# A change to a kernel

A Trainium2 kernel in raw Bass. Each change is traced through the code before it is run; then its result is given, and at the end why.

## The reference

~~~python
import numpy as np
import jax
import jax.numpy as jnp
def _softmax(x, axis=-1):
    return jax.nn.softmax(x, axis=axis)
def _gelu(x):
    return jax.nn.gelu(x, approximate=True)
def _silu(x):
    return jax.nn.silu(x)
def _sigmoid(x):
    return jax.nn.sigmoid(x)
def _layernorm(x, axis=-1, eps=1e-05):
    m = jnp.mean(x, axis=axis, keepdims=True)
    v = jnp.var(x, axis=axis, keepdims=True)
    return (x - m) / jnp.sqrt(v + eps)
def _scatter_add(tgt, idx, src, axis=0):
    return tgt.at[idx].add(src)
def _segment_sum(src, seg, n):
    return jax.ops.segment_sum(src, seg, n)
kernel_name = 'mk_adj_resnorm_d1_adj_r2_8a946d'
def setup_inputs(seed: int=0):
    np.random.seed(seed)
    _w = jnp.asarray
    def _rec_inputs():
        import jax
        import jax.numpy as jnp
        _gk = jax.random.key(seed)
        x = -9.806e-05 + 1 * jax.random.normal(jax.random.fold_in(_gk, 1), (4096, 64), jnp.float32)
        _a = jax.random.bernoulli(jax.random.fold_in(_gk, 2), 0.00195312, (4096, 4096))
        adj = _a.astype(jnp.int32)
        return (x, adj)
    x, adj = _rec_inputs()
    def _L0_gnn_setup():
        import jax, jax.numpy as jnp
        import numpy as np
        N = 4096
        D = 64
        NEG_INF = -9000000000000000.0
        LEAKY_SLOPE = 0.01
        key = jax.random.key(seed)
        k1, k2, k3 = jax.random.split(key, 3)
        h = jax.random.normal(k1, (N, D), dtype=jnp.float32)
        adj = jax.random.randint(k2, (N, N), 0, 2, dtype=jnp.int32)
        bound = float(np.sqrt(6.0 / (2 * D + 1)))
        a = jax.random.uniform(k3, (2 * D, 1), dtype=jnp.float32, minval=-bound, maxval=bound)
        return {'h': h, 'adj': adj, 'a': a}
    _L0_gnn_all = _L0_gnn_setup()
    _L0_gnn_in = {k: v for k, v in _L0_gnn_all.items() if k in ('a',)}
    del _L0_gnn_all
    return {'x': x, 'adj': adj, 'L0_gnn_a': _L0_gnn_in['a']}
def reference(x, adj, L0_gnn_a):
    import jax
    import jax.numpy as jnp
    def _L0_gnn_ref(h, adj, a):
        import jax, jax.numpy as jnp
        import numpy as np
        N = 4096
        D = 64
        NEG_INF = -9000000000000000.0
        LEAKY_SLOPE = 0.01
        a1 = a[:D, 0]
        a2 = a[D:, 0]
        src = h @ a1
        dst = h @ a2
        e = src[:, None] + dst[None, :]
        e = jnp.where(e > 0, e, LEAKY_SLOPE * e)
        e = jnp.where(adj > 0, e, NEG_INF)
        attention = jax.nn.softmax(e, axis=1)
        h_prime = attention @ h
        return h_prime
    x = _layernorm(x + _L0_gnn_ref(x, adj, L0_gnn_a), axis=-1)
    return x
_drawn_inputs = setup_inputs
def setup_inputs(seed=0):
    import zlib
    import numpy as np
    out = dict(_drawn_inputs(seed))
    spreads = {}
    factors = {}
    for name, (base, spread) in spreads.items():
        noise = np.random.default_rng([zlib.crc32(name.encode()), seed]).standard_normal(out[name].shape)
        drawn = base * np.exp(spread * noise) if base else spread * noise
        out[name] = jnp.asarray(drawn.astype(out[name].dtype))
    for name, factor in factors.items():
        out[name] = (out[name] * factor).astype(out[name].dtype)
    return out
~~~

## The kernel

This version passes the check below. Parts that the changes do not touch are left out, as marked.

~~~python
from contextlib import ExitStack
import concourse.bass as bass
from concourse import mybir
import numpy as np
ALU = mybir.AluOpType
ACT = mybir.ActivationFunctionType
AX_X = mybir.AxisListType.X
F32 = mybir.dt.float32
F16 = mybir.dt.float16
BF16 = mybir.dt.bfloat16
FP8 = mybir.dt.float8e4
I32 = mybir.dt.int32
RMAX = bass.bass_isa.ReduceOp.max
P = 128
SLOPE = 0.01
# ... lines 16 to 22 left out
MAX_SPREAD = 9.0
MIN_X, MAX_X = 0.5, 16.0
def gat_layernorm(nc, x, adj, a, out):
    N, D = x.shape
    NB = N // P
    T = 4
    C = NB // T
    H = 2
    UW = N // H
    UB = UW // P
    U = T * H
    W = D + 1
    BANK = 512
    Q = 4
    x_b = x.rearrange("(b p) d -> p b d", p=P)
    out_b = out.rearrange("(b p) d -> p b d", p=P)
    adj_b = adj.rearrange("(b p) j -> b p j", p=P)
    a_row = a.rearrange("(a n) o -> o a n", a=2)
    a_col = a.rearrange("(a n) o -> n (a o)", a=2)
    with ExitStack() as ctx:
        def sb(name, shape, dt):
            return ctx.enter_context(nc.sbuf_tensor(name, shape, dt))
        def pb(name, shape, dt):
            return ctx.enter_context(nc.psum_tensor(name, shape, dt))
# ... lines 47 to 59 stand in the diff
        neg_half = sb("neg_half", [P, T], F32)
        xs = sb("xs", [P, NB, W], F32)
        d_all = sb("d_all", [P, N], F32)
        g = sb("g", [P, 2, NB, 2, W], F16)
        ns = sb("ns", [P, NB], F32)
# ... lines 65 to 78 stand in the diff
        spread = sb("spread", [P, 4], F32)
        e12 = sb("e12", [P, 2, NB], F32)
        u = sb("u", [P, 3, NB], F32)
        f = sb("f", [P, 2, NB], F32)
        above = sb("above", [P, T, 2 * W], F32)
        both = sb("both", [P, T, 2 * W], F32)
        total = sb("total", [P, T, W], F32)
        empty = sb("empty", [P, T], F32)
        den = sb("den", [P, T], F32)
        rden = sb("rden", [P, T], F32)
        fill = sb("fill", [P, T, D], F32)
        full = sb("full", [P, T, D], F32)
        att = sb("att", [P, T, D], F32)
        z = sb("z", [P, T, D], F32)
        zsum = sb("zsum", [P, T], F32)
        mean = sb("mean", [P, T], F32)
        zc = sb("zc", [P, T, D], F32)
        sq = sb("sq", [P, T, D], F32)
        vsum = sb("vsum", [P, T], F32)
        vmean = sb("vmean", [P, T], F32)
# ... lines 99 to 108 stand in the diff
        acc = pb("acc", [P, T, BANK], F32)
        def words(ap):
            return ap.bitcast(F32)
        def early_bank(k):
            return acc[:, k, :] if k < T else pt[:, (k - T) // 2, :].bitcast(F32)[:, (k % 2) * BANK:(k % 2 + 1) * BANK]
# ... lines 114 to 126 stand in the diff
        top_ready = sem("top_ready")
        bias_ready = sem("bias_ready")
        e_ready = sem("e_ready")
        e_scaled = sem("e_scaled")
        g32_ready = sem("g32_ready")
        ghi_ready = sem("ghi_ready")
        g_ready = sem("g_ready")
        flag_step = sem("flag_step")
        flag_ready = sem("flag_ready")
        u_step = sem("u_step")
        u_ready = sem("u_ready")
        f_ready = sem("f_ready")
        ff_ready = sem("ff_ready")
        tree_step = sem("tree_step")
# ... lines 141 to 147 stand in the diff
        transposed = sem("transposed")
        turned_ready = sem("turned_ready")
        products_done = sem("products_done")
        above_ready = sem("above_ready")
        sums_taken = sem("sums_taken")
        total_ready = sem("total_ready")
        den_step = sem("den_step")
        rden_ready = sem("rden_ready")
        rows_step = sem("rows_step")
        z_ready = sem("z_ready")
        zsum_ready = sem("zsum_ready")
        sq_ready = sem("sq_ready")
        vsum_ready = sem("vsum_ready")
# ... lines 161 to 167 stand in the diff
        gen_weights = sem("gen_weights")
        gen_turned = sem("gen_turned")
        gen_copied = sem("gen_copied")
# ... lines 171 to 176 left out
        def general(eng):
            eng.wait_ge(flag_ready, 1)
# ... lines 179 to 181 left out
        def at(c, m, back=0):
            n = c * U + (m + 1 - back)
            return None if isinstance(n, int) and n < 1 else n
        def tile(c, t):
            n = c * T + t
            return slice(n, n + 1) if isinstance(n, int) else bass.ds(n, 1)
        @block.sync
        def _(sp):
# ... lines 190 to 206 stand in the diff
                    sp.dma_start(gx, x.rearrange("(k p) d -> k p d", p=P)[k]).then_inc(gen_loaded, 16)
                def store_tile(k):
                    sp.wait_ge(gen_res, k + 1)
                    sp.dma_start(out.rearrange("(k p) d -> k p d", p=P)[k], gy[:, 3, :]).then_inc(gen_stored, 16)
                    sp.wait_ge(gen_stored, (k + 1) * 16)
                load_tile(0)
                with sp.Fori(0, NB - 1) as k:
# ... lines 214 to 217 left out
        def _(pe):
            def products_wait(c, m):
                pe.wait_ge(turned_ready, at(c, m))
                if m % H == 0:
                    pe.wait_ge(sums_taken, c * T + (m // H + 1))
            def transposes(c, m, then=None):
                c, m = unit(c, m)
                pe.wait_ge(code_ready, at(c, m))
                if at(c, m, 2) is not None:
                    pe.wait_ge(turned_ready, at(c, m, 2))
                for b in range(UB):
                    if then and b == UB - 1:
                        products_wait(*unit(*then))
                    last = nc.tensor.transpose(pt[:, m % 2, b * P:(b + 1) * P],
                                               code[:, m % CODES, b * P:(b + 1) * P], ident16[:, :])
                last.then_inc(transposed, 1)
            def products(c, m):
                t = m // H
                for b in range(UB):
                    blk = (m % H) * UB + b
                    planes = turned[:, m % TURNED, b * P:(b + 1) * P].bitcast(FP8).rearrange("p (i h) -> p h i", h=2)
                    nc.tensor.matmul(acc[:, t, 0:2 * W], planes[:, 1, :],
                                     g[:, 0, blk, :, :].rearrange("p h w -> p (h w)"),
                                     start=(blk == 0), stop=(blk == NB - 1), skip_group_check=True)
                    last = nc.tensor.matmul(acc[:, t, 2 * W:4 * W], planes[:, 0, :],
# ... lines 243 to 277 stand in the diff
                    transposes(c, m + 2, (c, m + 1))
            for m in range(U):
                products(C - 1, m)
                if m + 2 < U:
                    transposes(C - 1, m + 2, (C - 1, m + 1))
# ... lines 283 to 288 stand in the diff
                        if h >= 1:
                            pe.wait_ge(gen_copied, k * 4 + h)
                        for b in range(8):
                            last = nc.tensor.transpose(early_bank(T + b // 4)[:, (b % 4) * P:(b % 4 + 1) * P],
                                                       ge[:, (h * 8 + b) * P:(h * 8 + b + 1) * P], ident[:, :])
                        last.then_inc(gen_turned, 1)
                    pe.wait_ge(gen_copied, k * 4 + 4)
                    for b in range(NB):
                        last = nc.tensor.matmul(acc[:, 0, 0:D], gt[:, b * P:(b + 1) * P], xs[:, b, 0:D],
                                                start=(b == 0), stop=(b == NB - 1))
                    last.then_inc(gen_summed, 1)
# ... lines 300 to 327 stand in the diff
            nc.scalar.activation(f[:, 1, :], u[:, 2, :], ACT.Exp, scale=SLOPE - 1.0).then_inc(f_ready, 1)
# ... lines 329 to 347 stand in the diff
            with act.Fori(1, C - 1) as c:
                chunk(c)
            chunk(C - 1, last=True)
            with general(act):
                with act.Fori(0, NB) as k:
                    act.wait_ge(gen_masked, k + 1)
                    nc.scalar.activation(ge, ge, ACT.Exp, bias=gv[:, 2:3], scale=1.0,
# ... lines 355 to 357 left out
        def rows_out(eng, ops, c, link):
            eng.wait_ge(rden_ready, c + 1)
            link(ops.tensor_tensor(fill[:, :, :], mean_row[:, 0:D].unsqueeze(1).to_broadcast([P, T, D]),
                                   empty[:, :].unsqueeze(2).to_broadcast([P, T, D]), ALU.mult))
            link(ops.tensor_tensor(full[:, :, :], total[:, :, 0:D], fill[:, :, :], ALU.add))
            link(ops.tensor_tensor(att[:, :, :], full[:, :, :], rden[:, :].unsqueeze(2).to_broadcast([P, T, D]),
                                   ALU.mult))
            rows = slice(c * T, (c + 1) * T) if isinstance(c, int) else bass.ds(c * T, T)
            ops.tensor_tensor(z[:, :, :], att[:, :, :], xs[:, rows, 0:D], ALU.add).then_inc(z_ready, 1)
        def centre(eng, ops, c, link):
            eng.wait_ge(zsum_ready, c + 1)
            link(ops.tensor_tensor(mean[:, :], zsum[:, :], inv_d[:, :], ALU.mult))
            link(ops.tensor_tensor(zc[:, :, :], z[:, :, :], mean[:, :].unsqueeze(2).to_broadcast([P, T, D]),
                                   ALU.subtract))
            ops.tensor_tensor(sq[:, :, :], zc[:, :, :], zc[:, :, :], ALU.mult).then_inc(sq_ready, 1)
        ROWS_STEPS = 8
        @block.vector
        def _(dve):
            def threshold(c, m):
                c, m = unit(c, m)
                if at(c, m, THRS) is not None:
                    dve.wait_ge(code_ready, at(c, m, THRS))
                nc.vector.tensor_scalar(thr[:, m % THRS, :], d_all[:, (m % H) * UW:(m % H + 1) * UW],
                                        ns[:, tile(c, m // H)], BELOW, ALU.is_gt, ALU.max).then_inc(thr_ready, 1)
            def combine(c, m):
                dve.wait_ge(thr_ready, at(c, m))
                dve.wait_ge(clean_ready, at(c, m))
                if at(c, m, CODES) is not None:
                    dve.wait_ge(transposed, at(c, m, CODES))
                nc.vector.tensor_tensor(code[:, m % CODES, :], clean[:, m % CLEANS, :], thr[:, m % THRS, :],
                                        ALU.min).then_inc(code_ready, 1)
            def take_sums(c, t):
                dve.wait_ge(products_done, at(c, t * H + H - 1))
                if t == 0 and not (isinstance(c, int) and c == 0):
                    dve.wait_ge(total_ready, c)
                nc.vector.tensor_scalar(above[:, t, :], acc[:, t, 0:2 * W], ff[:, 0, tile(c, t)], None,
                                        ALU.mult).then_inc(above_ready, 1)
                dve.wait_ge(above_ready, c * T + (t + 1))
                nc.vector.scalar_tensor_tensor(out=both[:, t, :], in0=acc[:, t, 2 * W:4 * W],
                                               scalar=ff[:, 1, tile(c, t)], in1=above[:, t, :],
                                               op0=ALU.mult, op1=ALU.add).then_inc(sums_taken, 1)
            def recip_den(c):
                dve.wait_ge(total_ready, c + 1)
                nc.vector.tensor_scalar(empty[:, :], total[:, :, D], 0.0, None, ALU.is_equal).then_inc(den_step, 1)
                dve.wait_ge(den_step, c * 2 + 1)
                nc.vector.scalar_tensor_tensor(out=den[:, :], in0=empty[:, :], scalar=float(N), in1=total[:, :, D],
                                               op0=ALU.mult, op1=ALU.add).then_inc(den_step, 1)
                dve.wait_ge(den_step, c * 2 + 2)
                nc.vector.reciprocal(rden[:, :], den[:, :]).then_inc(rden_ready, 1)
            def sum_z(c):
                dve.wait_ge(z_ready, c + 1)
                nc.vector.tensor_reduce(zsum[:, :], z[:, :, :], AX_X, ALU.add).then_inc(zsum_ready, 1)
# ... lines 410 to 471 stand in the diff
                        if m == 5:
# ... lines 473 to 502 stand in the diff
                    def glink(ins):
                        chain[0] += 1
                        ins.then_inc(gen_step, 1)
                        dve.wait_ge(gen_step, k * STEPS + chain[0])
                    dve.wait_ge(gen_loaded, (k + 1) * 32)
                    glink(nc.vector.tensor_tensor(gy[:, 0, :], gx, a_rows[:, 0, :], ALU.mult))
                    glink(nc.vector.tensor_reduce(gv[:, 0:1], gy[:, 0, :], AX_X, ALU.add))
                    glink(nc.vector.tensor_scalar(gt, d_all[:, :], gv[:, 0:1], None, ALU.add))
# ... lines 511 to 518 left out
                    nc.vector.tensor_scalar(gv[:, 2:3], gv[:, 1:2], -1.0, None, ALU.mult).then_inc(gen_masked, 1)
# ... lines 520 to 529 left out
                    glink(nc.vector.tensor_scalar(gy[:, 2, :], gy[:, 1, :], gv[:, 6:7], None, ALU.add))
                    glink(nc.vector.tensor_tensor(gy[:, 0, :], gy[:, 2, :], gy[:, 2, :], ALU.mult))
                    glink(nc.vector.tensor_reduce(gv[:, 5:6], gy[:, 0, :], AX_X, ALU.add))
                    nc.vector.tensor_scalar(gv[:, 7:8], gv[:, 5:6], 1.0 / D, EPS, ALU.mult,
                                            ALU.add).then_inc(gen_var, 1)
                    dve.wait_ge(gen_dev, k + 1)
                    glink(nc.vector.reciprocal(gv[:, 9:10], gv[:, 8:9]))
                    nc.vector.tensor_scalar(gy[:, 3, :], gy[:, 2, :], gv[:, 9:10], None, ALU.mult).then_inc(gen_res, 1)
# ... lines 538 to 557 stand in the diff
            while half > 1:
                half //= 2
                pool.wait_ge(tree_step, steps)
                ins = nc.gpsimd.tensor_tensor(tree[:, 0:half, :], tree[:, 0:half, :], tree[:, half:2 * half, :],
# ... lines 562 to 569 stand in the diff
                link(nc.gpsimd.tensor_tensor(vmean[:, :], vsum[:, :], inv_d[:, :], ALU.mult))
                link(nc.gpsimd.tensor_tensor(var[:, :], vmean[:, :], eps[:, :], ALU.add))
                nc.gpsimd.tensor_tensor(rstd[:, :], var[:, :], neg_half[:, :], ALU.pow).then_inc(rstd_ready, 1)
                pool.wait_ge(rstd_ready, c + 1)
            with pool.Fori(0, C - 1) as c:
                chain = [0]
                def link(ins):
                    chain[0] += 1
                    ins.then_inc(rows_step, 1)
                    pool.wait_ge(rows_step, c * ROWS_STEPS + chain[0])
                pool.wait_ge(sums_taken, c * T + 2 * T)
                nc.gpsimd.tensor_tensor(total[:, :, :], both[:, :, 0:W], both[:, :, W:2 * W],
                                        ALU.add).then_inc(total_ready, 1)
                rows_out(pool, nc.gpsimd, c, link)
                centre(pool, nc.gpsimd, c, link)
                deviation(c, link)
                link(nc.gpsimd.tensor_tensor(res[:, :, :], zc[:, :, :],
                                             rstd[:, :].unsqueeze(2).to_broadcast([P, T, D]), ALU.mult))
# ... lines 588 to 599 stand in the diff
    from concourse import mybir as _mybir
    from concourse.bass_utils import run_bass_kernel_spmd as _run
# ... lines 602 to 612 left out
~~~

## The check

Each version is built for the chip and then run in the instruction-level simulator with its race detector on. The run must end, and the outputs must be finite and agree with the reference within bounds. A version can fail by a data race, a semaphore race, a deadlock, NaN or inf, wrong values, a read of memory that it has not written, or a refusal by the build. The simulator fills memory that was never written with NaN and refuses most reads of bytes that still belong to an earlier tile.

## Change 1, to the kernel above

~~~diff
--- before.py
+++ after.py
@@ -47,13 +47,14 @@
         def sem(name):
             return ctx.enter_context(nc.semaphore(name))
         CLEANS, THRS, CODES, TURNED = 4, 4, 2, 2
-        ring = sb("ring", [P, T, N], I32)
+        ring = sb("ring", [P, U, UW], I32)
         clean = sb("clean", [P, CLEANS, UW], BF16)
         thr = sb("thr", [P, THRS, UW], BF16)
         code = sb("code", [P, CODES, UW], BF16)
         turned = sb("turned", [P, TURNED, UW], BF16)
         ident = sb("ident", [P, P], F32)
         ident16 = sb("ident16", [P, P], BF16)
+        ident16h = sb("ident16h", [P, P], F16)
         ones = sb("ones", [P, P], F32)
         eps = sb("eps", [P, T], F32)
         inv_d = sb("inv_d", [P, T], F32)
@@ -65,14 +66,16 @@
         ff = sb("ff", [P, 2, NB], F32)
         mean_row = sb("mean_row", [P, W], F32)
         flag = sb("flag", [P, 1], I32)
-        early = sb("early", [P, 2 * NB * W], F32)
-        xt = early[0:D, 0:N]
-        g32 = early[:, :].rearrange("p (w b n) -> p w b n", w=2, n=W)
+        x16 = sb("x16", [P, NB, 2, D], F16)
+        xt16 = sb("xt16", [P, N], F16)
+        g32 = sb("g32", [P, 2, NB, W], F32)
+        prod = g32[:, :, :, 0:D]
         tree = sb("tree", [P, NB // 2, W], F32)
-        a_cols = sb("a_cols", [D, 2], F32)
         a_rows = sb("a_rows", [P, 2, D], F32)
-        a_rep = sb("a_rep", [D, P], F32)
-        sd = sb("sd", [P, NB, 2], F32)
+        a_cols = sb("a_cols", [P, 2], F32)
+        a16 = sb("a16", [P, 2], F16)
+        a_rep = sb("a_rep", [P, 2, P], F16)
+        sd = sb("sd", [P, 2, NB], F32)
         stats = sb("stats", [P, 3], F32)
         top = sb("top", [P, 3], F32)
         bias = sb("bias", [P, 2], F32)
@@ -99,10 +102,11 @@
         var = sb("var", [P, T], F32)
         rstd = sb("rstd", [P, T], F32)
         res = sb("res", [P, T, D], F32)
-        gadj = ring[:, 0, :]
-        ge = ring[:, 1, :].bitcast(F32)
-        gt = ring[:, 2, :].bitcast(F32)
+        gadj, ge, gt = (ring[:, k * H:(k + 1) * H, :].rearrange("p h w -> p (h w)") for k in range(3))
+        ge, gt = ge.bitcast(F32), gt.bitcast(F32)
         gv = sb("gv", [P, 10], F32)
+        gxt = gt[0:D, 0:BANK]
+        gen_rep = gt[0:D, BANK:BANK + P]
         gx = att[:, 0, :]
         gy = sq
         pt = pb("pt", [P, 2, 2 * UW // 2], BF16)
@@ -114,13 +118,20 @@
         x_loaded = [sem(f"x_loaded{q}") for q in range(Q)]
         a_loaded = sem("a_loaded")
         zeroed = sem("zeroed")
-        consts_ready = sem("consts_ready")
+        x_high = sem("x_high")
+        x_low = sem("x_low")
+        a16_step = sem("a16_step")
+        a_rep_ready = sem("a_rep_ready")
         x_transposed = sem("x_transposed")
         xt_copied = sem("xt_copied")
-        a_rep_ready = sem("a_rep_ready")
-        sd_summed = sem("sd_summed")
-        sd_ready = sem("sd_ready")
+        dot_d = sem("dot_d")
+        dot_s = sem("dot_s")
+        d_ready = sem("d_ready")
+        s_ready = sem("s_ready")
         ns_ready = sem("ns_ready")
+        absmax_ready = sem("absmax_ready")
+        absmax_top = sem("absmax_top")
+        consts_ready = sem("consts_ready")
         d_summed = sem("d_summed")
         d_copied = sem("d_copied")
         stats_ready = sem("stats_ready")
@@ -141,7 +152,7 @@
         tree_ready = sem("tree_ready")
         mean_summed = sem("mean_summed")
         mean_ready = sem("mean_ready")
-        tile_loaded = [sem(f"tile_loaded{t}") for t in range(T)]
+        unit_loaded = [sem(f"unit_loaded{m}") for m in range(U)]
         clean_ready = sem("clean_ready")
         thr_ready = sem("thr_ready")
         code_ready = sem("code_ready")
@@ -161,7 +172,11 @@
         rstd_ready = sem("rstd_ready")
         res_ready = sem("res_ready")
         res_stored = sem("res_stored")
+        last_var = sem("last_var")
         last_stored = sem("last_stored")
+        gen_ready = sem("gen_ready")
+        gen_xt = sem("gen_xt")
+        gen_d = sem("gen_d")
         gen_loaded = sem("gen_loaded")
         gen_step = sem("gen_step")
         gen_masked = sem("gen_masked")
@@ -190,17 +205,19 @@
             bq = NB // Q
             for q in range(Q):
                 sp.dma_start(xs[:, q * bq:(q + 1) * bq, 0:D], x_b[:, q * bq:(q + 1) * bq, :]).then_inc(x_loaded[q], 16)
-            def load(c, t):
-                sp.dma_start(ring[:, t, :], adj_b[c * T + t]).then_inc(tile_loaded[t], 16)
+            def load(c, m):
+                sp.dma_start(ring[:, m, :], adj_b[c * T + m // H, :, (m % H) * UW:(m % H + 1) * UW])\
+                    .then_inc(unit_loaded[m], 16)
+            for m in range(U):
+                load(0, m)
+            with sp.Fori(1, C) as c:
+                for m in range(U):
+                    sp.wait_ge(clean_ready, c * U + (m + 1 - U))
+                    load(c, m)
             for t in range(T):
-                load(0, t)
-            with sp.Fori(1, C) as c:
-                for t in range(T):
-                    sp.wait_ge(clean_ready, c * U + (t * H + H - U))
-                    load(c, t)
-            sp.wait_ge(res_ready, 1)
-            sp.dma_start(out_b[:, (C - 1) * T:, :], res[:, :, :]).then_inc(last_stored, 16)
-            sp.wait_ge(last_stored, 16)
+                sp.wait_ge(res_ready, t + 1)
+                sp.dma_start(out_b[:, (C - 1) * T + t, :], res[:, t, :]).then_inc(last_stored, 16)
+            sp.wait_ge(last_stored, T * 16)
             with general(sp):
                 def load_tile(k):
                     sp.dma_start(gadj, adj_b[k]).then_inc(gen_loaded, 16)
@@ -243,35 +260,30 @@
                                             g[:, 1, blk, :, :].rearrange("p h w -> p (h w)"),
                                             start=False, stop=(blk == NB - 1), skip_group_check=True)
                 last.then_inc(products_done, 1)
-            pe.wait_ge(consts_ready, 7)
-            for k in range(NB // 4):
-                if k % 2 == 0:
-                    pe.wait_ge(x_loaded[k // 2], 16)
-                for b in range(4):
-                    last = nc.tensor.transpose(early_bank(k)[0:D, b * P:(b + 1) * P], xs[:, 4 * k + b, 0:D],
-                                               ident[:, :])
+            pe.wait_ge(consts_ready, 8)
+            for q in range(Q):
+                pe.wait_ge(x_high, q + 1)
+                pe.wait_ge(x_low, q + 1)
+                for b in range(NB // Q):
+                    last = nc.tensor.transpose(early_bank(q).bitcast(F16)[:, b * P:(b + 1) * P],
+                                               x16[:, q * (NB // Q) + b, :, :].rearrange("p h d -> p (h d)"),
+                                               ident16h[:, :])
                 last.then_inc(x_transposed, 1)
-            pe.wait_ge(a_loaded, 32)
-            pe.wait_ge(xt_copied, NB // 4)
-            for b in range(NB):
-                last = nc.tensor.matmul(early_bank(0)[:, 2 * b:2 * b + 2], xt[:, b * P:(b + 1) * P], a_cols[:, :],
-                                        start=(b == 0), stop=(b == NB - 1), skip_group_check=True)
-            last.then_inc(sd_summed, 1)
-            pe.wait_ge(a_rep_ready, 1)
-            for k in range(1, N // BANK + 1):
-                if k == N // BANK:
-                    pe.wait_ge(sd_ready, 1)
-                nc.tensor.matmul(early_bank(k % 8), a_rep[:, :], xt[:, (k - 1) * BANK:k * BANK],
-                                 start=True, stop=True).then_inc(d_summed, 1)
-            pe.wait_ge(tree_ready, 1)
-            pe.wait_ge(d_copied, 1)
-            nc.tensor.matmul(early_bank(1)[:, 0:W], ones[:, :], tree[:, 0, :], start=True, stop=True)\
-                .then_inc(mean_summed, 1)
+            pe.wait_ge(a_rep_ready, 2)
+            for k in range(N // BANK):
+                pe.wait_ge(xt_copied, max(k // 2 + 1, k - 3))
+                for h in range(2):
+                    last = nc.tensor.matmul(early_bank((k + T) % 8), a_rep[:, h, :], xt16[:, k * BANK:(k + 1) * BANK],
+                                            start=(h == 0), stop=(h == 1))
+                last.then_inc(d_summed, 1)
             pe.wait_ge(d_copied, N // BANK)
             transposes(0, 0)
+            transposes(0, 1, (0, 0))
+            pe.wait_ge(tree_ready, 1)
+            nc.tensor.matmul(early_bank(T - 1)[:, 0:W], ones[:, :], tree[:, 0, :], start=True, stop=True)\
+                .then_inc(mean_summed, 1)
             pe.wait_ge(mean_ready, 1)
             pe.wait_ge(g_ready, 2)
-            transposes(0, 1, (0, 0))
             with pe.Fori(0, C - 1) as c:
                 for m in range(U):
                     products(c, m)
@@ -283,6 +295,18 @@
                 elif m + 1 < U:
                     products_wait(C - 1, m + 1)
             with general(pe):
+                pe.wait_ge(gen_ready, 1)
+                for k in range(N // BANK):
+                    if k >= 1:
+                        pe.wait_ge(gen_d, 2 * k)
+                    for b in range(4):
+                        last = nc.tensor.transpose(early_bank(T)[0:D, b * P:(b + 1) * P], xs[:, 4 * k + b, 0:D],
+                                                   ident[:, :])
+                    last.then_inc(gen_xt, 1)
+                    pe.wait_ge(gen_d, 2 * k + 1)
+                    nc.tensor.matmul(early_bank(T + 2), gen_rep[:, :], gxt[:, :], start=True, stop=True)\
+                        .then_inc(gen_xt, 1)
+                pe.wait_ge(gen_d, 2 * (N // BANK))
                 with pe.Fori(0, NB) as k:
                     pe.wait_ge(gen_weights, k + 1)
                     for h in range(4):
@@ -300,28 +324,35 @@
         @block.scalar
         def _(act):
             with nc.allow_non_contiguous_dma(reason="256 bytes of a"):
-                act.dma_start(a_cols[:, :], a_col).then_inc(a_loaded, 16)
+                act.dma_start(a_cols[0:D, :], a_col).then_inc(a_loaded, 16)
+            with nc.allow_non_contiguous_dma(reason="256 bytes of a"):
+                act.dma_start(a_cols[D:P, :], a_col).then_inc(a_loaded, 16)
             act.dma_start(a_rows[:, :, :], a_row.to_broadcast([P, 2, D])).then_inc(a_loaded, 16)
             def clean_adj(c, m):
                 c, m = unit(c, m)
-                if m % H == 0:
-                    act.wait_ge(tile_loaded[m // H], (c + 1) * 16)
+                act.wait_ge(unit_loaded[m], (c + 1) * 16)
                 if at(c, m, CLEANS) is not None:
                     act.wait_ge(code_ready, at(c, m, CLEANS))
-                nc.scalar.activation(clean[:, m % CLEANS, :], ring[:, m // H, (m % H) * UW:(m % H + 1) * UW],
-                                     ACT.Relu).then_inc(clean_ready, 1)
+                nc.scalar.activation(clean[:, m % CLEANS, :], ring[:, m, :], ACT.Relu).then_inc(clean_ready, 1)
             def turn(c, m):
                 act.wait_ge(transposed, at(c, m))
                 if at(c, m, TURNED) is not None:
                     act.wait_ge(products_done, at(c, m, TURNED))
                 nc.scalar.copy(words(turned[:, m % TURNED, :]), words(pt[:, m % 2, :])).then_inc(turned_ready, 1)
-            for k in range(NB // 4):
-                act.wait_ge(x_transposed, k + 1)
-                nc.scalar.copy(xt[:, k * BANK:(k + 1) * BANK], early_bank(k)[0:D, :]).then_inc(xt_copied, 1)
+            for q in range(Q):
+                act.wait_ge(x_loaded[q], 16)
+                bs = slice(q * (NB // Q), (q + 1) * (NB // Q))
+                nc.scalar.copy(x16[:, bs, 0, :], xs[:, bs, 0:D]).then_inc(x_high, 1)
+            for q in range(Q):
+                act.wait_ge(x_transposed, q + 1)
+                nc.scalar.copy(words(xt16[:, q * (N // Q):(q + 1) * (N // Q)]), early_bank(q)).then_inc(xt_copied, 1)
+            for k in range(N // BANK):
+                act.wait_ge(d_summed, k + 1)
+                nc.scalar.copy(d_all[:, k * BANK:(k + 1) * BANK], early_bank((k + T) % 8)).then_inc(d_copied, 1)
             act.wait_ge(bias_ready, 2)
-            nc.scalar.activation(e12[:, 0, :], sd[:, :, 1], ACT.Exp, bias=bias[:, 0:1], scale=1.0)\
+            nc.scalar.activation(e12[:, 0, :], sd[:, 1, :], ACT.Exp, bias=bias[:, 0:1], scale=1.0)\
                 .then_inc(e_ready, 1)
-            nc.scalar.activation(e12[:, 1, :], sd[:, :, 1], ACT.Exp, bias=bias[:, 1:2], scale=SLOPE)\
+            nc.scalar.activation(e12[:, 1, :], sd[:, 1, :], ACT.Exp, bias=bias[:, 1:2], scale=SLOPE)\
                 .then_inc(e_ready, 1)
             act.wait_ge(u_ready, 2)
             nc.scalar.activation(f[:, 0, :], u[:, 1, :], ACT.Exp, scale=1.0 - SLOPE).then_inc(f_ready, 1)
@@ -329,19 +360,14 @@
             act.wait_ge(f_ready, 2)
             nc.scalar.mul(ff[:, 0, :], f[:, 0, :], 1.0 / ABOVE_BYTE).then_inc(ff_ready, 1)
             nc.scalar.mul(ff[:, 1, :], f[:, 1, :], 1.0 / BELOW_BYTE).then_inc(ff_ready, 1)
-            for k in range(1, N // BANK + 1):
-                act.wait_ge(d_summed, k)
-                nc.scalar.copy(d_all[:, (k - 1) * BANK:k * BANK], early_bank(k % 8)).then_inc(d_copied, 1)
-            act.wait_ge(mean_summed, 1)
-            nc.scalar.copy(mean_row[:, :], early_bank(1)[:, 0:W]).then_inc(mean_ready, 1)
             clean_adj(0, 0)
             clean_adj(0, 1)
-            for w in range(2):
-                act.wait_ge(g32_ready, w + 1)
-                nc.scalar.copy(g[:, w, :, 0, :], g32[:, w, :, :]).then_inc(ghi_ready, 1)
             def chunk(c, first=False, last=False):
                 for m in range(U):
                     turn(c, m)
+                    if first and m == 0:
+                        act.wait_ge(mean_summed, 1)
+                        nc.scalar.copy(mean_row[:, :], early_bank(T - 1)[:, 0:W]).then_inc(mean_ready, 1)
                     if not (last and m + 2 >= U):
                         clean_adj(c, m + 2)
             chunk(0, first=True)
@@ -410,62 +436,80 @@
             def sum_sq(c):
                 dve.wait_ge(sq_ready, c + 1)
                 nc.vector.tensor_reduce(vsum[:, :], sq[:, :, :], AX_X, ALU.add).then_inc(vsum_ready, 1)
-            dve.wait_ge(a_loaded, 32)
-            nc.vector.tensor_copy(a_rep[:, :], a_cols[:, 1:2].to_broadcast([D, P])).then_inc(a_rep_ready, 1)
+            dve.wait_ge(a_loaded, 48)
+            nc.vector.tensor_copy(a16[:, 0:1], a_cols[:, 1:2]).then_inc(a16_step, 1)
+            dve.wait_ge(a16_step, 1)
+            nc.vector.tensor_tensor(a16[:, 1:2], a_cols[:, 1:2], a16[:, 0:1], ALU.subtract).then_inc(a16_step, 1)
+            dve.wait_ge(a16_step, 2)
+            for h in range(2):
+                nc.vector.tensor_copy(a_rep[:, h, :], a16[:, h:h + 1].to_broadcast([P, P])).then_inc(a_rep_ready, 1)
             for q in range(Q):
                 dve.wait_ge(x_loaded[q], 16)
-            nc.vector.tensor_reduce(stats[:, 2:3], xs[:, :, 0:D], mybir.AxisListType.XY, ALU.max,
-                                    apply_absolute_value=True)
-            dve.wait_ge(sd_summed, 1)
-            nc.vector.tensor_copy(sd[:, :, :].rearrange("p b w -> p (b w)"), early_bank(0)[:, 0:2 * NB])\
-                .then_inc(sd_ready, 1)
-            dve.wait_ge(sd_ready, 1)
-            nc.vector.tensor_scalar(ns[:, :], sd[:, :, 0], -1.0, None, ALU.mult).then_inc(ns_ready, 1)
-            nc.vector.tensor_reduce(stats[:, 0:1], sd[:, :, 1], AX_X, ALU.max)
-            nc.vector.tensor_reduce(stats[:, 1:2], sd[:, :, 1], AX_X, ALU.min, negate=True).then_inc(stats_ready, 1)
+                bs = slice(q * (NB // Q), (q + 1) * (NB // Q))
+                nc.vector.tensor_tensor(prod[:, 1, bs, :], xs[:, bs, 0:D],
+                                        a_rows[:, 1:2, :].to_broadcast([P, NB // Q, D]), ALU.mult).then_inc(dot_d, 1)
+                dve.wait_ge(dot_d, q + 1)
+                nc.vector.tensor_reduce(sd[:, 1, bs], prod[:, 1, bs, :], AX_X, ALU.add).then_inc(d_ready, 1)
+            dve.wait_ge(d_ready, Q)
+            nc.vector.tensor_reduce(stats[:, 0:1], sd[:, 1, :], AX_X, ALU.max)
+            nc.vector.tensor_reduce(stats[:, 1:2], sd[:, 1, :], AX_X, ALU.min, negate=True).then_inc(stats_ready, 1)
+            dve.wait_ge(dot_s, 1)
+            nc.vector.tensor_reduce(sd[:, 0, :], prod[:, 0, :, :], AX_X, ALU.add).then_inc(s_ready, 1)
             dve.wait_ge(top_ready, 1)
             nc.vector.tensor_scalar(bias[:, 0:1], top[:, 0:1], -1.0, None, ALU.mult).then_inc(bias_ready, 1)
             nc.vector.tensor_scalar(bias[:, 1:2], top[:, 0:1], -SLOPE, None, ALU.mult).then_inc(bias_ready, 1)
-            nc.vector.tensor_scalar(u[:, 0, :], sd[:, :, 0], top[:, 0:1], None, ALU.add).then_inc(u_step, 1)
-            nc.vector.tensor_scalar(spread[:, 0:1], top[:, 0:1], top[:, 1:2], MAX_SPREAD, ALU.add,
-                                    ALU.is_le).then_inc(flag_step, 1)
-            nc.vector.tensor_scalar(spread[:, 1:2], top[:, 2:3], MIN_X, None, ALU.is_ge).then_inc(flag_step, 1)
+            dve.wait_ge(s_ready, 1)
+            nc.vector.tensor_scalar(ns[:, :], sd[:, 0, :], -1.0, None, ALU.mult).then_inc(ns_ready, 1)
+            nc.vector.tensor_scalar(u[:, 0, :], sd[:, 0, :], top[:, 0:1], None, ALU.add).then_inc(u_step, 1)
             dve.wait_ge(u_step, 1)
             nc.vector.tensor_scalar(u[:, 1, :], u[:, 0, :], 0.0, None, ALU.min).then_inc(u_ready, 1)
             nc.vector.tensor_scalar(u[:, 2, :], u[:, 0, :], 0.0, None, ALU.max).then_inc(u_ready, 1)
             dve.wait_ge(e_ready, 2)
             nc.vector.tensor_scalar(e12[:, :, :], e12[:, :, :], G_SCALE, None, ALU.mult).then_inc(e_scaled, 1)
-            dve.wait_ge(flag_step, 2)
-            nc.vector.scalar_tensor_tensor(out=spread[:, 2:3], in0=top[:, 2:3], scalar=MAX_X, in1=spread[:, 1:2],
-                                           op0=ALU.is_le, op1=ALU.mult).then_inc(flag_step, 1)
-            dve.wait_ge(flag_step, 3)
-            nc.vector.tensor_tensor(spread[:, 3:4], spread[:, 0:1], spread[:, 2:3], ALU.mult).then_inc(flag_step, 1)
-            dve.wait_ge(flag_step, 4)
-            nc.vector.tensor_scalar(flag[:, :], spread[:, 3:4], -1.0, 1.0, ALU.mult, ALU.add).then_inc(flag_ready, 1)
             dve.wait_ge(e_scaled, 1)
-            dve.wait_ge(d_summed, N // BANK)
             for w in range(2):
                 nc.vector.tensor_tensor(g32[:, w, :, :], xs[:, :, :],
                                         e12[:, w, :].unsqueeze(2).to_broadcast([P, NB, W]),
                                         ALU.mult).then_inc(g32_ready, 1)
-            dve.wait_ge(d_copied, N // BANK)
-            dve.wait_ge(ns_ready, 1)
-            threshold(0, 0)
-            for w in range(2):
-                dve.wait_ge(ghi_ready, w + 1)
-                nc.vector.tensor_tensor(g[:, w, :, 1, :], g32[:, w, :, :], g[:, w, :, 0, :],
-                                        ALU.subtract).then_inc(g_ready, 1)
+                dve.wait_ge(g32_ready, w + 1)
+                nc.vector.tensor_copy(g[:, w, :, 0, :], g32[:, w, :, :]).then_inc(ghi_ready, 1)
+                if w == 0:
+                    dve.wait_ge(d_copied, N // BANK)
+                    dve.wait_ge(ns_ready, 1)
+                    threshold(0, 0)
+                    threshold(0, 1)
+                    combine(0, 0)
+            dve.wait_ge(ghi_ready, 2)
+            nc.vector.tensor_tensor(g[:, 1, :, 1, :], g32[:, 1, :, :], g[:, 1, :, 0, :],
+                                    ALU.subtract).then_inc(g_ready, 1)
+            combine(0, 1)
+            nc.vector.tensor_reduce(stats[:, 2:3], xs[:, :, 0:D], mybir.AxisListType.XY, ALU.max,
+                                    apply_absolute_value=True).then_inc(absmax_ready, 1)
             dve.sem_inc(sums_taken, T)
             dve.wait_ge(ff_ready, 2)
+            def raise_flag():
+                dve.wait_ge(absmax_top, 1)
+                nc.vector.tensor_scalar(spread[:, 0:1], top[:, 0:1], top[:, 1:2], MAX_SPREAD, ALU.add,
+                                        ALU.is_le).then_inc(flag_step, 1)
+                nc.vector.tensor_scalar(spread[:, 1:2], top[:, 2:3], MIN_X, None, ALU.is_ge).then_inc(flag_step, 1)
+                dve.wait_ge(flag_step, 2)
+                nc.vector.scalar_tensor_tensor(out=spread[:, 2:3], in0=top[:, 2:3], scalar=MAX_X,
+                                               in1=spread[:, 1:2], op0=ALU.is_le,
+                                               op1=ALU.mult).then_inc(flag_step, 1)
+                dve.wait_ge(flag_step, 3)
+                nc.vector.tensor_tensor(spread[:, 3:4], spread[:, 0:1], spread[:, 2:3],
+                                        ALU.mult).then_inc(flag_step, 1)
+                dve.wait_ge(flag_step, 4)
+                nc.vector.tensor_scalar(flag[:, :], spread[:, 3:4], -1.0, 1.0, ALU.mult,
+                                        ALU.add).then_inc(flag_ready, 1)
             def chunk(c, first=False, last=False):
                 for m in range(U):
-                    if not (last and m + 1 == U):
+                    if not (last and m + 1 == U) and not (first and m == 0):
                         threshold(c, m + 1)
-                    combine(c, m)
+                    if not (first and m < 2):
+                        combine(c, m)
                     if m in (0, 2) and not first:
                         take_sums(c - 1, T - 2 + m // 2)
-                    if m in (4, 6):
-                        take_sums(c, m // 2 - 2)
                     if not first:
                         if m == 3:
                             recip_den(c - 1)
@@ -473,30 +517,55 @@
                             sum_z(c - 1)
                         if m == 6:
                             sum_sq(c - 1)
+                    elif m == 3:
+                        raise_flag()
+                    if m in (4, 6):
+                        take_sums(c, m // 2 - 2)
+            done = [(C - 1) * ROWS_STEPS]
+            def link(ins):
+                done[0] += 1
+                ins.then_inc(rows_step, 1)
+                dve.wait_ge(rows_step, done[0])
+            def last_rows(t):
+                dve.wait_ge(sums_taken, T + (C - 1) * T + t + 1)
+                link(nc.vector.tensor_tensor(total[:, t, :], both[:, t, 0:W], both[:, t, W:2 * W], ALU.add))
+                link(nc.vector.tensor_scalar(empty[:, t:t + 1], total[:, t, D:W], 0.0, None, ALU.is_equal))
+                link(nc.vector.scalar_tensor_tensor(out=den[:, t:t + 1], in0=empty[:, t:t + 1], scalar=float(N),
+                                                    in1=total[:, t, D:W], op0=ALU.mult, op1=ALU.add))
+                nc.vector.reciprocal(rden[:, t:t + 1], den[:, t:t + 1])
+                link(nc.vector.scalar_tensor_tensor(out=full[:, t, :], in0=mean_row[:, 0:D],
+                                                    scalar=empty[:, t:t + 1], in1=total[:, t, 0:D],
+                                                    op0=ALU.mult, op1=ALU.add))
+                link(nc.vector.scalar_tensor_tensor(out=z[:, t, :], in0=full[:, t, :], scalar=rden[:, t:t + 1],
+                                                    in1=xs[:, (C - 1) * T + t, 0:D], op0=ALU.mult, op1=ALU.add))
+                link(nc.vector.tensor_reduce(zsum[:, t:t + 1], z[:, t, :], AX_X, ALU.add))
+                link(nc.vector.scalar_tensor_tensor(out=zc[:, t, :], in0=zsum[:, t:t + 1].to_broadcast([P, D]),
+                                                    scalar=-1.0 / D, in1=z[:, t, :], op0=ALU.mult, op1=ALU.add))
+                link(nc.vector.tensor_tensor(sq[:, t, :], zc[:, t, :], zc[:, t, :], ALU.mult))
+                nc.vector.tensor_reduce(vsum[:, t:t + 1], sq[:, t, :], AX_X, ALU.add).then_inc(vsum_ready, 1)
+            def last_scale(t):
+                dve.wait_ge(rstd_ready, C + t)
+                nc.vector.tensor_scalar(res[:, t, :], zc[:, t, :], rstd[:, t:t + 1], None,
+                                        ALU.mult).then_inc(res_ready, 1)
             chunk(0, first=True)
             with dve.Fori(1, C - 1) as c:
                 chunk(c)
             chunk(C - 1, last=True)
-            end = [C * ROWS_STEPS - ROWS_STEPS]
-            def link(ins):
-                end[0] += 1
-                ins.then_inc(rows_step, 1)
-                dve.wait_ge(rows_step, end[0])
-            take_sums(C - 1, T - 2)
-            take_sums(C - 1, T - 1)
             dve.wait_ge(res_stored, (C - 1) * 16)
-            dve.wait_ge(sums_taken, T + C * T)
-            nc.vector.tensor_tensor(total[:, :, :], both[:, :, 0:W], both[:, :, W:2 * W],
-                                    ALU.add).then_inc(total_ready, 1)
-            recip_den(C - 1)
-            rows_out(dve, nc.vector, C - 1, link)
-            sum_z(C - 1)
-            centre(dve, nc.vector, C - 1, link)
-            sum_sq(C - 1)
-            dve.wait_ge(rstd_ready, C)
-            nc.vector.tensor_tensor(res[:, :, :], zc[:, :, :], rstd[:, :].unsqueeze(2).to_broadcast([P, T, D]),
-                                    ALU.mult).then_inc(res_ready, 1)
+            for t in range(T):
+                if t >= 2:
+                    take_sums(C - 1, t)
+                last_rows(t)
+                last_scale(t)
             with general(dve):
+                dve.wait_ge(clean_ready, C * U)
+                nc.vector.tensor_copy(gen_rep, a_cols[0:D, 1:2].to_broadcast([D, P])).then_inc(gen_ready, 1)
+                for k in range(N // BANK):
+                    dve.wait_ge(gen_xt, 2 * k + 1)
+                    nc.vector.tensor_copy(gxt, early_bank(T)[0:D, :]).then_inc(gen_d, 1)
+                    dve.wait_ge(gen_xt, 2 * k + 2)
+                    nc.vector.tensor_copy(d_all[:, k * BANK:(k + 1) * BANK], early_bank(T + 2)).then_inc(gen_d, 1)
+                dve.wait_ge(gen_d, 2 * (N // BANK))
                 STEPS = 16
                 with dve.Fori(0, NB) as k:
                     chain = [0]
@@ -538,20 +607,28 @@
                     assert chain[0] == STEPS
         @block.gpsimd
         def _(pool):
-            for square in (ident, ident16):
+            for square in (ident16h, ident16, ident):
                 nc.gpsimd.memset(square[:, :], 0.0).then_inc(zeroed, 1)
             nc.gpsimd.memset(xs[:, :, D:W], 1.0).then_inc(consts_ready, 1)
             nc.gpsimd.memset(ones[:, :], 1.0).then_inc(consts_ready, 1)
             nc.gpsimd.memset(eps[:, :], EPS).then_inc(consts_ready, 1)
             nc.gpsimd.memset(inv_d[:, :], 1.0 / D).then_inc(consts_ready, 1)
             nc.gpsimd.memset(neg_half[:, :], -0.5).then_inc(consts_ready, 1)
-            pool.wait_ge(zeroed, 2)
-            for square in (ident, ident16):
+            pool.wait_ge(zeroed, 3)
+            for square in (ident16h, ident16, ident):
                 nc.gpsimd.affine_select(out=square[:, :], in_=square[:, :], compare_op=ALU.not_equal, fill=1.0,
                                         base=0, pattern=[[-1, P]], channel_multiplier=1).then_inc(consts_ready, 1)
             for q in range(Q):
-                pool.wait_ge(x_loaded[q], 16)
-            pool.wait_ge(consts_ready, 7)
+                pool.wait_ge(x_high, q + 1)
+                bs = slice(q * (NB // Q), (q + 1) * (NB // Q))
+                nc.gpsimd.tensor_tensor(x16[:, bs, 1, :], xs[:, bs, 0:D], x16[:, bs, 0, :],
+                                        ALU.subtract).then_inc(x_low, 1)
+            pool.wait_ge(stats_ready, 1)
+            nc.gpsimd.partition_all_reduce(top[:, 0:2], stats[:, 0:2], P, RMAX).then_inc(top_ready, 1)
+            pool.wait_ge(a_loaded, 48)
+            nc.gpsimd.tensor_tensor(prod[:, 0, :, :], xs[:, :, 0:D], a_rows[:, 0:1, :].to_broadcast([P, NB, D]),
+                                    ALU.mult).then_inc(dot_s, 1)
+            pool.wait_ge(consts_ready, 8)
             half = NB // 2
             nc.gpsimd.tensor_tensor(tree[:, :, :], xs[:, 0:half, :], xs[:, half:NB, :], ALU.add).then_inc(tree_step, 1)
             steps = 1
@@ -562,8 +639,11 @@
                                               ALU.add)
                 ins.then_inc(tree_step if half > 1 else tree_ready, 1)
                 steps += 1
-            pool.wait_ge(stats_ready, 1)
-            nc.gpsimd.partition_all_reduce(top[:, :], stats[:, :], P, RMAX).then_inc(top_ready, 1)
+            pool.wait_ge(ghi_ready, 1)
+            nc.gpsimd.tensor_tensor(g[:, 0, :, 1, :], g32[:, 0, :, :], g[:, 0, :, 0, :],
+                                    ALU.subtract).then_inc(g_ready, 1)
+            pool.wait_ge(absmax_ready, 1)
+            nc.gpsimd.partition_all_reduce(top[:, 2:3], stats[:, 2:3], P, RMAX).then_inc(absmax_top, 1)
             pool.wait_ge(mean_ready, 1)
             def deviation(c, link):
                 pool.wait_ge(vsum_ready, c + 1)
@@ -588,12 +668,16 @@
                 pool.dma_start(out_b[:, bass.ds(c * T, T), :], res[:, :, :]).then_inc(res_stored, 16)
                 pool.wait_ge(res_stored, (c + 1) * 16)
                 assert chain[0] == ROWS_STEPS
-            end = [C * ROWS_STEPS - 3]
-            def last_link(ins):
-                end[0] += 1
-                ins.then_inc(rows_step, 1)
-                pool.wait_ge(rows_step, end[0])
-            deviation(C - 1, last_link)
+            for t in range(T):
+                pool.wait_ge(vsum_ready, C + t)
+                nc.gpsimd.tensor_tensor(vmean[:, t:t + 1], vsum[:, t:t + 1], inv_d[:, t:t + 1],
+                                        ALU.mult).then_inc(last_var, 1)
+                pool.wait_ge(last_var, 2 * t + 1)
+                nc.gpsimd.tensor_tensor(var[:, t:t + 1], vmean[:, t:t + 1], eps[:, t:t + 1],
+                                        ALU.add).then_inc(last_var, 1)
+                pool.wait_ge(last_var, 2 * t + 2)
+                nc.gpsimd.tensor_tensor(rstd[:, t:t + 1], var[:, t:t + 1], neg_half[:, t:t + 1],
+                                        ALU.pow).then_inc(rstd_ready, 1)
 def kernel(x, adj, L0_gnn_a):
     import numpy as _np
     import concourse.bacc as _bacc
~~~

### Trace

1. Hunks in order.
   - `ring` becomes [P, 8, 2048], same bytes; `ident16h` is new.
   - `early` is replaced by `x16`, `xt16`, `g32` (alias `prod`), `a16`; `a_cols`, `a_rep`, `sd` are reshaped.
   - The general path's aliases `gadj`, `ge`, `gt`, `gxt`, `gen_rep` move.
   - Semaphores are new or renamed.
   - SP loads half tiles and stores the last chunk row block by row block.
   - PE gets fp16 transposes, split `d` matmuls, an earlier `transposes(0, 1, ...)`, a later mean matmul, and a general prelude.
   - ACT makes `x16` high halves, copies `d` earlier, and copies the mean inside chunk 0.
   - DVE computes `sd` by products, splits `g`, moves the flag, and gets a per-t tail.
   - Pool makes low halves, one product, one low part of `g`, a split all-reduce and a per-t tail.

2. Does SBUF still hold it? Bytes per partition: ring 65536; clean, thr, code, turned 49152 (114688); ident, ident16, ident16h, ones 1536 (116224); eps, inv_d, neg_half 48; xs 8320; d_all 16384; g 16640; ns 128 (157744). Then ff 256, mean_row 260, flag 4, x16 8192, xt16 8192, g32 16640, tree 4160 (195448). Then a_rows 512, a_cols 8, a16 4, a_rep 512, sd 256, stats, top, bias 32, spread 16 (196788). Then e12, u, f 896; above, both 4160; total 1040; the [P,T] and [P,T,D] tensors 7312; gv 40: 210236. The Trainium skill's SBUF page leaves about 208 KiB. The margin is about 2,600 bytes, and rounding some twenty small tensors up to 32 bytes costs under 700. It fits.

3. SP and ACT on the ring. `load(c, m)` waits `clean_ready` of c*8+m+1-8; c=1, m=0 waits 1, m=7 waits 8; c=7, m=7 waits 56. Each is the cleaning of that slot one chunk earlier. `act.wait_ge(unit_loaded[m], (c + 1) * 16)`: one transfer per semaphore is in flight, since the next load follows the clean. Sound.

4. Split of x. ACT waits `x_loaded[q]`, writes `x16[..., 0, :]`, increments `x_high`. Pool waits `x_high` and writes the low half. PE waits both, and `consts_ready` 8: five memsets plus three `affine_select`s make 8. Each bank takes eight [128,128] fp16 blocks, 1024 halves, 2 KiB. Output dtype equals input dtype, as a transpose requires. Transposed rows are (h d), matching `a_rep` over 128 partitions, because `a_cols` receives `a` twice through partitions 0-63 and 64-127. The sum is (x_hi + x_lo)·a_h over h = 0, 1. Could the ACT copy through `words(...)` damage halves? A finite fp16 upper half cannot form an fp32 exponent of 255; subnormal words can occur, and the ScalarE tables page reports subnormals in its bitwise corpus. Even a flushed low half would move `d` only minutely.

5. Banks of the `d` matmuls: (k+4)%8 gives 4,5,6,7,0,1,2,3. Waits on `xt_copied`: 1,1,2,2,3,3,4,4. k=4 overwrites bank 0, copied at 1; k=7 overwrites bank 3, copied at 4. Columns k*512 belong to copy k//2, covered. ACT reads the bank only after `d_summed` k+1. `transposes(0, 0)` takes banks 4-5 after `d_copied` 8. No conflict.

6. Could the reordered start deadlock? PE's `transposes(0, 1, (0, 0))` needs `code_ready` 2, `turned_ready` 1 and `sums_taken` 1. DVE reaches `combine(0, 0)` after `clean_ready` 1; ACT issues both cleans before its chunk. `combine(0, 1)` waits only `ghi_ready` 2 from itself and `clean_ready` 2; then the absmax reduction and `sem_inc(sums_taken, T)` follow without waits on PE. ACT does `turn(0, 0)`, then waits `mean_summed`; PE gets there after `tree_ready`. Pool's tree needs `stats_ready`, `a_loaded` 48 and `consts_ready` 8, none from PE. Pool then needs `ghi_ready` 1 and `absmax_ready`, both from DVE. `g_ready` 2 is one increment by Pool and one by DVE, waited for at its full total. The cycle does not exist.

7. The mean matmul writes acc bank 3 after `d_copied` 8; `products(0, 6)` reuses it after PE waited `mean_ready`. Fine.

8. Does DVE's `g32` product see the ones in `xs[:, :, D:W]`? Pool raises `top_ready` now before its own wait on `consts_ready`, but on a compute instruction issued after the memset, so that edge still carries it. Another chain does too: PE waits `consts_ready` 8, its `d_summed` is waited for by ACT eight times before `e12`, and DVE waits `e_ready` 2 before the product. Ordered.

9. `prod` shares bytes with `g32`. DVE's reads of `prod[:, 1]` end by `d_ready` 4; Pool's write of `prod[:, 0]` is waited for by `dot_s`, and its reduction by `s_ready`, all before `g32`. Pool reads `xs` through `x_high`, which ACT raised after the load, and `a_rows` after 48. Pool's subtraction waits `ghi_ready` 1, and DVE's copy followed `g32_ready` 1. Every word of `g32` is written afresh by the product, column D included.

10. Flag. `raise_flag` at chunk 0, m=3 waits `absmax_top`; Pool reduces `stats[:, 2:3]` after `absmax_ready`. The two all-reduces write disjoint columns of `top`. `flag_step` reaches 4 as waited.

11. Chunk 0 order. Thresholds 0 and 1 come early, then m=1 issues 2, m=2 issues 3 and `combine(0, 2)`, which waits `transposed` 1. No unit is skipped or repeated. Moving `take_sums` after `sum_z` and `sum_sq` makes m=6 wait `sq_ready` first; Pool needs only DVE's earlier `zsum_ready` for that.

12. Tail. `done` starts at 56: Pool's eight links times seven chunks, all complete at `res_stored` 112, which DVE awaits. `last_rows(0)` waits `sums_taken` 4+28+1 = 33; the last chunk takes t=0 and 1 (34), and t=2, 3 come before their rows. `total[:, t, D:W]` is [P,1], matching `empty` and `den`. The suspect is `reciprocal(rden)` with no increment, read as a scalar two instructions later. The next instruction, `full`, increments and is waited for; the Trainium skill's VectorE page says one intervening op or a semaphore removes the stale read, and the PSUM page calls the queue strict FIFO. Both stand here.

13. Pool tail: `vsum_ready` has 7 from the loop, so C+t = 8..11 matches; `last_var` waits 2t+1, 2t+2; `rstd_ready` likewise 8..11. SP waits `res_ready` t+1, whose only increments are these, and `last_stored` 64, the full total of four stores.

14. General path, taken only with the flag up: `gen_rep` writes the ring after `clean_ready` 64; `gen_d` and `gen_xt` alternate 2k+1, 2k+2. Its use of `gt` before the loop ends at `gen_d` 16. The left-out lines are not judged.

15. Weighing: no fault survives. The riskiest new access is the read of the ones column of `xs`, closed by `pe.wait_ge(consts_ready, 8)` through `d_summed` and `e_ready`; next is the unsignalled `rden`, closed by the link on `full`. The small space margin is the remaining doubt. The forecast is a pass.

Verdict before the run: it passes the check (chance of passing: 85 in 100).

### Result

The version passed the check.

## Why change 1 passed

A near version failed with a data race:

~~~text
PsumBankConflict: PSUM bank conflict (core 0): PE WRITE(pt) and the earlier Activation READ(pt) both use PSUM bank 0, partitions 0-31, and nothing orders them: the earlier instruction is Activation instruction #28 and engine PE is only synchronized with Activation instructions through #26.
Prior Instruction I-1350 : ACT TensorCopy wait:S[mean_summed]>=1 out=[dt.float32@mean_row_set:[[65, 128], [1, 65]]] in=[dt.float32@pt_set:[[2048, 128], [1, 65]]]  update:S[mean_ready]++1
[cut]
~~~

From that version to this one:

~~~diff
--- before.py
+++ after.py
@@ -277,13 +277,12 @@
                                             start=(h == 0), stop=(h == 1))
                 last.then_inc(d_summed, 1)
-            pe.wait_ge(tree_ready, 1)
-            pe.wait_ge(d_copied, 1)
-            nc.tensor.matmul(early_bank(T)[:, 0:W], ones[:, :], tree[:, 0, :], start=True, stop=True)\
-                .then_inc(mean_summed, 1)
             pe.wait_ge(d_copied, N // BANK)
             transposes(0, 0)
+            transposes(0, 1, (0, 0))
+            pe.wait_ge(tree_ready, 1)
+            nc.tensor.matmul(early_bank(T - 1)[:, 0:W], ones[:, :], tree[:, 0, :], start=True, stop=True)\
+                .then_inc(mean_summed, 1)
             pe.wait_ge(mean_ready, 1)
             pe.wait_ge(g_ready, 2)
-            transposes(0, 1, (0, 0))
             with pe.Fori(0, C - 1) as c:
                 for m in range(U):
@@ -364,9 +363,10 @@
             clean_adj(0, 0)
             clean_adj(0, 1)
-            act.wait_ge(mean_summed, 1)
-            nc.scalar.copy(mean_row[:, :], early_bank(T)[:, 0:W]).then_inc(mean_ready, 1)
             def chunk(c, first=False, last=False):
                 for m in range(U):
                     turn(c, m)
+                    if first and m == 0:
+                        act.wait_ge(mean_summed, 1)
+                        nc.scalar.copy(mean_row[:, :], early_bank(T - 1)[:, 0:W]).then_inc(mean_ready, 1)
                     if not (last and m + 2 >= U):
                         clean_adj(c, m + 2)
~~~

The mean matmul borrows a PSUM bank that other PE work reuses, so ACT's copy into `mean_row` must end before PE writes that bank again. In the near version it used `early_bank(T)`, the first bank of `pt[:, 0, ...]`. PE then waited `d_copied` 8 and, inside `transposes(0, 0)`, `code_ready` 1, neither of which covers that copy, and wrote that bank, while `mean_ready` was waited for afterwards. The message names that PE write to `pt` (likely the first transpose) against the earlier ACT read that raises `mean_ready`, on PSUM bank 0, with PE synchronized with ACT only through #26 and the copy being #28.

Here the matmul uses `early_bank(T - 1)`, bank 3 of `acc`. Its previous user, the `d` matmul of k = 7, was copied out by `d_copied` 8. Its next user is `products(0, 6)`, after `pe.wait_ge(mean_ready, 1)`.

The ACT half of the move matters too. PE's `transposes(0, 1, (0, 0))` waits `turned_ready` 1 before the mean matmul, so the copy must follow `turn(0, 0)`. A `mean_summed` wait ahead of that turn would close a cycle (not run).

The rule comes from the message, and the PSUM page agrees: two engines on one bank and quadrant need an ordering.

On a chip. No chip run of this version is shown, and a pass in the simulator leaves that open.

The trace in hindsight. The forecast was right. Step 7 decided it: bank 3 of `acc`, next written by `products(0, 6)` after the `mean_ready` wait; step 6 ruled out a cycle over `turned_ready` and `mean_summed`. Steps 1 and 6 are false in a detail. Step 1 says that the aliases `gxt` and `gen_rep` move, but the diff adds them. Step 6 says `combine(0, 1)` "waits only `ghi_ready` 2 from itself and `clean_ready` 2"; `combine` also waits `thr_ready` 2, raised by DVE's own earlier `threshold(0, 1)`, so no cycle follows. Step 15 ranked the ones column of `xs` as the riskiest access and left out the mean's bank, where the near version failed. The pass settles the space doubt of step 2, whose padding figure was a guess, and the checker's view of the unsignalled `rden` in step 12. Step 4's fallback covers only the low rows of `xt16`: a word flushed in a high row would also drop a neighbouring node's high half, which need not be minute. Step 14 did not judge the left-out general-path lines, and that path remains unproved.

To carry over. When a matmul borrows a PSUM bank for a one-off result, find the next PE write to that bank and check that PE waits on the reader's semaphore before it. If the reader's copy is moved, check that it does not wait ahead of work that the matmul itself needs.
